# A change to a kernel

A Trainium2 kernel in raw Bass. Each change is traced through the code before it is run; then its result is given, and at the end why.

## The inputs

From the reference program:

~~~python
kernel_name = 'mk_macaron_d2_jaxref_r8_7617b0'
~~~

The reference program's inputs, by name, type and shape:

~~~text
L0_attn_x: float32 [4, 1024, 256]
L0_attn_wq: float32 [256, 256]
L0_attn_wk: float32 [256, 256]
L0_attn_wv: float32 [256, 256]
L0_attn_wo: float32 [256, 256]
L0_ffn_wq_gate: int32 [704, 256]
L0_ffn_s_gate: float32 [704]
L0_ffn_wq_up: int32 [704, 256]
L0_ffn_s_up: float32 [704]
L0_ffn_wq_down: int32 [256, 704]
L0_ffn_s_down: float32 [256]
L1_attn_W_qkv: float32 [256, 768]
L1_attn_W_o: float32 [256, 256]
L1_ffn_w_norm: float32 [256]
L1_ffn_w_router: float32 [256, 32]
L1_ffn_w_gate: float32 [32, 256, 176]
L1_ffn_w_up: float32 [32, 256, 176]
L1_ffn_w_down: float32 [32, 176, 256]
L1_ffn_sw_gate: float32 [256, 704]
L1_ffn_sw_up: float32 [256, 704]
L1_ffn_sw_down: float32 [704, 256]
L1_ffn_w_shared_gate: float32 [256, 1]
~~~

## The kernel

This version passes the check below. Parts that the changes do not touch are left out, as marked.

~~~python
import itertools
from contextlib import ExitStack
import concourse.bass as bass
from concourse import mybir
import numpy as np
F32 = mybir.dt.float32
BF16 = mybir.dt.bfloat16
F16 = mybir.dt.float16
I32 = mybir.dt.int32
U32 = mybir.dt.uint32
ALU = mybir.AluOpType
ACT = mybir.ActivationFunctionType
AX = mybir.AxisListType
P = 128
B, T, D = 4, 1024, 256
NTOK = B * T
NT = NTOK // P
TPB = T // P
KC = D // P
NH, HD = 16, 16
FF = 704
FB = -(-FF // P)
FM = (FB - 1) * P
FR = FF - FM
NE, TOPK, CAP, EF = 32, 4, 128, 176
EH = EF // 2
DEEP = 4
CT = 4
NCH = NT // CT
CW = CT * P
SUMS = 16
TRASH = P
# ... lines 33 to 38 stand in the diff
HLIFT = 2.0 ** -16
# ... lines 40 to 46 stand in the diff
NCONST = _at
NKEPT = CONST["spare"][1]
def hid(j):
    return min(P, FF - j * P)
def constants():
    c = np.zeros((P, NCONST), np.float32)
    p = np.arange(P)
    def put(name, a):
        lo, hi = CONST[name]
        c[:, lo:hi] = a.reshape(P, hi - lo)
# ... lines 57 to 63 stand in the diff
    put("token_hi", token // 64 + 1)
    put("token_lo", token % 64)
    put("spare", (NTOK + 64 + p)[:, None])
    slopes = (2.0 ** (-8.0 / np.arange(1, NH + 1, dtype=np.float32))).astype(np.float32)
    parts, rest = [], slopes.copy()
    for _ in range(3):
        part = (rest.view(np.uint32) & np.uint32(0xFFFF0000)).view(np.float32)
        parts.append(part)
        rest = rest - part
    rows = np.ones((P, NH, T), np.float32)
    rows[0:6] = np.stack(parts + parts, 0)[:, :, None]
    rows[6:9] = np.repeat(P * (np.arange(TPB) - TPB // 2), P)
    rows[9:12] = np.tile(p, TPB)
    halves = (np.ascontiguousarray(rows).view(np.uint32) >> 16).astype(np.uint16)
    put("rows", halves.reshape(P, NH * T).view(np.float32))
# ... lines 79 to 85 left out
    put("turns", np.tile(turns, (P // HD, 1, 1)))
    return c
class Core:
    def __init__(self, nc, ctx, dram):
        self.nc, self.dram, self.sems = nc, dram, []
        def sb(name, shape, dt=F32):
            return ctx.enter_context(nc.sbuf_tensor(name, shape, dt))
# ... lines 93 to 96 left out
        self.ident_b = sb("ident_b", [P, P], BF16)
        self.eps = sb("eps", [P, 2])
        self.rooted = sb("rooted", [P, 1])
    def first_weights(self, ctx):
# ... lines 101 to 104 left out
        self.hscale = ctx.enter_context(self.nc.sbuf_tensor("hscale", [P, FB, 2], F32))
        self.oscale = ctx.enter_context(self.nc.sbuf_tensor("oscale", [P, D], F32))
        self.wqkvT = ctx.enter_context(self.nc.sbuf_tensor("wqkvT", [P, KC, 3 * D], F32))
        self.woT = ctx.enter_context(self.nc.sbuf_tensor("woT", [P, KC, D], F32))
    def second_weights(self, ctx):
# ... lines 110 to 113 left out
        self.wqkvT = ctx.enter_context(self.nc.sbuf_tensor("wqkvT2", [P, KC, 3 * D], F32))
        self.woT = ctx.enter_context(self.nc.sbuf_tensor("woT2", [P, KC, D], F32))
# ... lines 116 to 121 left out
    def const(self, name):
        lo, hi = CONST[name]
        return self.consts[:, lo:hi]
def scope(core, ctx, start=START):
    nc = core.nc
    def sb(name, shape, dt=F32):
        return ctx.enter_context(nc.sbuf_tensor(name, shape, dt))
    def ps(name, shape, dt=F32):
        return ctx.enter_context(nc.psum_tensor(name, shape, dt))
    def sem(name, start=start):
        semaphore = nc.alloc_semaphore(name=name)
        if start:
            nc.sync.sem_inc(semaphore, start)
        core.sems.append(semaphore)
        return semaphore
    return sb, ps, sem
def prepare_phase(core):
    nc, dram = core.nc, core.dram
    with ExitStack() as ctx:
        sb, ps, sem = scope(core, ctx)
# ... lines 142 to 156 left out
        r_in, scaled, bned = sem("p_r_in"), sem("p_scaled"), sem("p_bned")
        tp = [ps(f"p_tp{i}", [P, 4, P]) for i in range(4)]
        c_in, s_in, w_in, x_in = sem("p_c_in"), sem("p_s_in", 0), sem("p_w_in"), [sem(f"p_x_in{b}") for b in range(B)]
        qg_in, qu_in, qd_in = sem("p_qg_in"), sem("p_qu_in"), sem("p_qd_in")
        deq, turned, kept = sem("p_deq"), sem("p_turned"), sem("p_kept")
        jobs = []
        for q, (src, dst) in enumerate(((fg, core.cgT), (fu, core.cuT))):
# ... lines 164 to 171 left out
        for w in range(4):
            dst = core.wqkvT if w < 3 else core.woT
# ... lines 174 to 180 left out
        with nc.Block() as block:
            @block.sync
            def _(sp):
# ... lines 184 to 197 left out
            def _(pool):
# ... lines 199 to 205 left out
            def _(act):
# ... lines 207 to 209 left out
                for n in range(len(jobs) // 4):
                    act.wait_ge(turned, START + n + 1)
                    for i in range(4):
                        _, rows, cols, dst = jobs[4 * n + i]
# ... lines 214 to 217 left out
            def _(dve):
# ... lines 219 to 221 left out
                nc.vector.tensor_copy(core.ident_b[:], core.const("ident"))
# ... lines 223 to 227 left out
                for j in range(FB):
                    r = hid(j)
                    nc.vector.tensor_scalar(fg[0:r, j, :], qg[0:r, j, :], ZERO_POINT, None, ALU.subtract).then_inc(deq, 1)
# ... lines 231 to 266 left out
            def _(pe):
                pe.wait_ge(c_in, START + 16)
                for n in range(len(jobs) // 4):
# ... lines 270 to 276 left out
                    for i in range(4):
                        src, rows, cols, _ = jobs[4 * n + i]
                        last = nc.tensor.transpose(tp[n % 4][0:cols, i, 0:rows], src, core.const("ident")[0:rows, 0:rows])
                    last.then_inc(turned, 1)
def ffn0_phase(core, tag):
    nc = core.nc
    START = 0
    with ExitStack() as ctx:
        sb, ps, sem = scope(core, ctx, START)
# ... lines 286 to 304 left out
        ident = core.const("ident")
        with nc.Block() as block:
            @block.tensor
            def _(pe):
# ... lines 309 to 352 left out
            def _(pool):
                def add(c, i):
# ... lines 355 to 367 left out
            def _(act):
# ... lines 369 to 377 left out
                def tanh(c, j):
# ... lines 379 to 382 left out
                    nc.scalar.activation(silu[0:r, j % 2, :], gate[0:r, j % 2, :], ACT.Tanh,
                                         scale=core.hscale[0:r, j, 0:1]).then_inc(silu_ready, 1)
# ... lines 385 to 395 left out
            def _(dve):
# ... lines 397 to 401 left out
                def mean_step(c, step):
                    if step == 0:
                        if c:
                            dve.wait_ge(normed, START + c * CT)
                        own = core.x[:, c * CT:(c + 1) * CT, :].rearrange("p i (a d) -> p i a d", a=SUMS)
# ... lines 407 to 492 left out
def mixture_phase(core, tag, load, final):
    nc, dram = core.nc, core.dram
    START = 0
    NR = NE + 1
    RT = 8
# ... lines 498 to 506 left out
    FIRST = NS * FB + 2
    per_slot = {}
    step, n = 0, FIRST
    while step < NE + LAG:
        k = min(2, NE + LAG - step)
        per_slot[slots[n]] = range(step, step + k)
        step, n = step + k, n + 1
# ... lines 514 to 524 left out
    with ExitStack() as ctx:
        sb, ps, sem = scope(core, ctx, START)
# ... lines 527 to 538 left out
        tri = sb(tag + "tri", [P, P], BF16)
# ... lines 540 to 553 left out
        before_ = sb(tag + "before", [P, 2, NE], BF16)
# ... lines 555 to 559 left out
        index = sb(tag + "index", [P, NE], I32)
# ... lines 561 to 588 left out
        ident = core.const("ident")
        with nc.Block() as block:
            @block.sync
            def _(sp):
# ... lines 593 to 649 left out
            def _(pool):
# ... lines 651 to 658 left out
                def add(e):
# ... lines 660 to 707 left out
            def _(pe):
# ... lines 709 to 840 left out
            def _(act):
# ... lines 842 to 907 left out
            def _(dve):
# ... lines 909 to 919 left out
                nc.vector.tensor_copy(tri[:], core.const("tri")).then_inc(setup, 1)
# ... lines 921 to 926 left out
                def hidden(c, j):
# ... lines 928 to 931 left out
                    nc.vector.scalar_tensor_tensor(out=silu2[0:r, j % 2, :], in0=silu[0:r, j % 2, :], scalar=1.0,
                                                   in1=bank[0:r, acc_bank(n), :], op0=ALU.add, op1=ALU.mult).then_inc(silu2_s, 1)
# ... lines 934 to 938 left out
                def residual(c, i):
# ... lines 940 to 942 left out
                    nc.vector.scalar_tensor_tensor(out=core.x[:, t, :], in0=bank[:, down_bank(c, i), 0:D], scalar=hgate[:, t:t + 1],
                                                   in1=core.x[:, t, :], op0=ALU.mult, op1=ALU.add).then_inc(x_done, 1)
# ... lines 945 to 950 left out
                def shift_logits(r):
# ... lines 952 to 957 left out
                    nc.vector.tensor_tensor(prob[:], lg[:, :, 0:NE], spread(lmax[:], 2, NE), ALU.subtract).then_inc(shifted, 1)
                def highest(r):
                    mine = hgate[:, r * RT:(r + 1) * RT]
                    dve.wait_ge(exp_s, START + 2 * r + 2)
                    nc.vector.tensor_scalar(mine, mine, 4.0, 4.0, ALU.mult, ALU.add).then_inc(gated, 1)
# ... lines 963 to 977 left out
                def count_experts(r):
# ... lines 979 to 981 left out
                    expert = spread(spread(core.const("expert"), 1, TOPK), 1, RT)
                    link(r, nc.vector.tensor_tensor(hot[:], expert, spread(topf[:], 3, NE), ALU.is_equal))
                    link(r, nc.vector.tensor_tensor(pairs[:], hot[:, :, 0:2, :], hot[:, :, 2:4, :], ALU.add))
                    nc.vector.tensor_tensor(mask[:], pairs[:, :, 0, :], pairs[:, :, 1, :], ALU.add).then_inc(masked, 1)
                def carry(r):
                    dve.wait_ge(masked, START + r + 1)
                    link(r, nc.vector.tensor_reduce(sums[:], mask[:].rearrange("p i e -> p e i"), AX.X, ALU.add))
                    if r:
                        nc.vector.tensor_tensor(before_[:, (r + 1) % 2, :], before_[:, r % 2, :], sums[:], ALU.add).then_inc(carried, 1)
                    else:
                        nc.vector.tensor_copy(before_[:, 1, :], sums[:]).then_inc(carried, 1)
                def locate(r):
# ... lines 994 to 996 left out
                    nc.vector.tensor_reduce(pos[:], hotr[:], AX.X, ALU.add).then_inc(pos_s, 1)
                def spot(r, half):
                    if r:
                        dve.wait_ge(tabled, START + (r - 1) * RT + (half + 1) * (RT // 2))
# ... lines 1001 to 1005 left out
                def list_experts():
                    dve.wait_ge(tabled, START + NS * RT)
                    nc.vector.tensor_scalar(free[:], table[:, 0, :], 0.0, None, ALU.is_equal)
                    nc.vector.tensor_scalar(place[:], table[:, 0, :], 64.0, -64.0, ALU.mult, ALU.add).then_inc(index_s, 1)
                    dve.wait_ge(index_s, START + 1)
                    nc.vector.tensor_tensor(place[:], place[:], table[:, 1, :], ALU.add).then_inc(index_s, 1)
                    dve.wait_ge(index_s, START + 2)
                    nc.vector.scalar_tensor_tensor(out=index[:], in0=free[:], scalar=core.const("spare"), in1=place[:],
                                                   op0=ALU.mult, op1=ALU.add).then_inc(index_s, 1)
                def expert_step(n):
                    e = n - 1
                    if 0 <= e < NE:
# ... lines 1018 to 1020 left out
                        nc.vector.scalar_tensor_tensor(out=e_silu2[:, e % 2, :], in0=e_silu[:, e % 2, :], scalar=1.0,
                                                       in1=e_gu[:, 0:EF], op0=ALU.add, op1=ALU.mult).then_inc(e_silu2_s, 1)
# ... lines 1023 to 1030 left out
                def finish(q):
# ... lines 1032 to 1034 left out
                    nc.vector.tensor_tensor(tiles, tiles, back_in[:, q % ROWS], ALU.add).then_inc(finished, 1)
# ... lines 1036 to 1079 left out
                if not final:
                    dve.wait_ge(stats, START + TPB // CT)
# ... lines 1082 to 1087 left out
    return u.to_broadcast(shape)
def attention_phase(core, tag, second):
    nc, dram = core.nc, core.dram
    START = 0
    W = 6 * HD + (6 if second else 0)
    WM = W + 3
    GH = 4
    NG = NH // GH
    BG = B * NG
    HALF = 512
    QH = T // HALF
    KPH = HALF // P
    VS = HD + 1
    SB = 3
    NJ = 8
# ... lines 1103 to 1108 stand in the diff
    C = len(chunks)
    AHEAD = (5 if second else 4) * C // U
    m_unit = next(u for u in range(U) if AHEAD + C * u // U >= C)
    y_unit = 2 + next(u for u in range(U) if units[u][0])
    y_late = 2
    def some(lo, hi):
        return [("chunk", s) for s in range(lo, min(hi, BG * C))]
    ahead_of_rows = ([("tokens", 0, n) for n in range(4)] + [("proj", 0, n) for n in range(NJ)]
                     + [("value", 0, n) for n in range(4)])
    between = {}
    for k in range(4):
        between[(16 + 4 * k) if second else (44 + 4 * k)] = ("tokens", 1, k)
        between[(31 + 4 * k) if second else (62 + 4 * k)] = ("value", 1, k)
    EARLY = 6 if second else 3
    for n in range(EARLY):
# ... lines 1124 to 1132 left out
    WIDE = len(opening) - 2 * SB
    closing = [("turn_y", BG - 1, 1)] + [(kind, B - 1, n) for kind, n in
               (("turn_o", 2), ("turn_o", 3), ("out", 2), ("out", 3))]
    def unit_of(kind, b, n):
        at = ((9, 14, 19, 24, 44, 49, 54, 59) if kind == "proj" else (28, 31, 34, 37))[n] * U // 16
        return (b - 1) * NG + at // U, at % U
    beside = {(n // U, n % U): some(C + AHEAD + C * n // U, C + AHEAD + C * (n + 1) // U) for n in range(BG * U)}
    for G in range(BG):
# ... lines 1141 to 1166 left out
    for n, x in enumerate(order):
        own = n % 5 if n < len(ahead_of_rows) else (n - len(ahead_of_rows) + 5) % 8 if n < WIDE else 5 + (n - WIDE) % SB
        banks[x], earlier[x], holder[own] = own, holder.get(own), x
    def freed_at(x):
        n = place[x]
        return START + (n_act[n] if x[0] in by_act else n + 1 - n_act[n])
    with ExitStack() as ctx:
        sb, ps, sem = scope(core, ctx, START)
# ... lines 1175 to 1178 left out
        R = sb(tag + "R", [P, HALF])
        parts = sb(tag + "parts", [P, 4, 3, HALF], BF16)
        QT = sb(tag + "QT", [WM, NH, T], BF16)
        KT = sb(tag + "KT", [WM, NH, T], BF16)
        V = sb(tag + "V", [P, TPB, NH, HD])
        Vg = sb(tag + "Vg", [P, NG, TPB, GH * VS + VW - VS])
        E = sb(tag + "E", [P, 2, GH, HALF])
        Ysb = sb(tag + "Ysb", [P, 2, HALF])
        rden = sb(tag + "rden", [P, 2, KPH, GH])
        mx = sb(tag + "mx", [P, 2, GH, TPB, 2])
        m = sb(tag + "m", [P, GH, TPB])
        mrest = sb(tag + "mrest", [P, GH, TPB])
        mparts = sb(tag + "mparts", [P, GH, 3, TPB], BF16)
        mT = sb(tag + "mT", [GH * 3 * TPB, P], BF16)
        yT = sb(tag + "yT", [P, 2, KC, 2 * P])
# ... lines 1194 to 1200 stand in the diff
        bank = ps(tag + "bank", [P, 8, HALF])
        ident, ident_b = core.const("ident"), core.ident_b
        names = ("root scales ones normed filled freed_dve freed_act "
                 "high rest mid split_s parted parted_dve rows_in v_group m_step m_rows scored exps pv y_kept y_step stats aggregated")
# ... lines 1205 to 1211 stand in the diff
            stats_rest, known_rest, root_rest = (sem(tag + n) for n in ("stats_rest", "known_rest", "root_rest"))
        written = [sem(f"{tag}written{s}") for s in range(4)]
        loaded = [sem(f"{tag}loaded{g}") for g in range(NG)]
        loaded_last = sem(tag + "loaded_last")
        def staged(b, n):
            if b == 0 and n >= 4:
                return y[:, 2 * (n - 4):2 * (n - 3), :].rearrange("p a d -> p (a d)"), E[:, 1, n - 4, :]
            return (E[:, 0, n, :], E[:, 1, n, :]) if b == 0 else (Z[:, n % 2, :], R[:])
        def slot(x):
            return bank[:, banks[x], :]
        def load_first(eng, n):
            eng.wait_ge(written[n], START + 16)
            dst, q, which = ((KT, 1, (1, 0, 2, 1, 0, 0)) if n < 2 else (QT, 0, (0, 0, 0, 1, 1, 2)))
            at_ = slice(n % 2 * HALF, (n % 2 + 1) * HALF)
# ... lines 1226 to 1229 left out
        with nc.Block() as block:
            @block.sync
            def _(sp):
# ... lines 1233 to 1235 left out
                if second:
                    sp.dma_start(QT[6 * HD:W], constant_rows(0, W - 6 * HD)).then_inc(rows_in, 16)
# ... lines 1238 to 1242 left out
                def write(b, n):
                    c, half = n // 2, n % 2
                    if b == 0 and n < 4:
                        sp.wait_ge(parted_dve, START + n + 1)
                    else:
                        sp.wait_ge(parted, START + b * NJ + n - 3)
                    dst = dram["parts"][b, 1 - c % 2, :, c // 2 * P:(c // 2 + 1) * P, half * HALF:(half + 1) * HALF]
                    sp.dma_start(dst.rearrange("s p t -> p s t"), parts[:, n % 4]).then_inc(written[n % 4], 16)
                def load(b, g):
                    for s in range(4):
                        sp.wait_ge(written[s], START + (2 * b + 1 + g // 2) * 16)
                    if b:
                        sp.wait_ge(scored, START + ((b - 1) * NG + g + 1) * 2 * U)
# ... lines 1256 to 1260 left out
                def rows(G):
                    sp.wait_ge(freed_dve, freed_at(("turn_m", G)))
                    for j in range(GH):
                        dst = QT[W:WM, G % NG * GH + j, :].rearrange("r (q c) -> r q c", c=P)
                        sp.dma_start(dst, mT[j * 3 * TPB:(j + 1) * 3 * TPB, :]).then_inc(m_rows, 16)
                write(0, 0)
                write(0, 1)
                load_first(sp, 0)
                write(0, 2)
                write(0, 3)
                load_first(sp, 2)
                load_first(sp, 3)
                load(0, 1)
                for n in range(4, NJ):
                    write(0, n)
                rows(0)
                load(0, 2)
                load(0, 3)
                todo = [(G * U + m_unit + 2, rows, (G + 1,)) for G in range(BG - 1)]
# ... lines 1280 to 1289 stand in the diff
            def _(pool):
                def split(b, n):
                    z, r = staged(b, n)
                    half, done, own = n % 2, b * NJ + n, b * NJ + n - 4
                    at_ = slice(half * HALF, (half + 1) * HALF)
                    p = parts[:, n % 4]
                    if second:
                        pool.wait_ge(freed_act, freed_at(("proj", b, n)))
                    else:
                        pool.wait_ge(shuffled, START + done + 1)
                        nc.gpsimd.tensor_tensor(z, z, turns[:, 0, at_], ALU.mult)
                        nc.gpsimd.tensor_tensor(r, r, turns[:, 1, at_], ALU.mult).then_inc(roped, 1)
                        pool.wait_ge(roped, START + 2 * own + 1)
                        nc.gpsimd.tensor_tensor(z, z, r, ALU.add).then_inc(roped, 1)
                        pool.wait_ge(roped, START + 2 * own + 2)
                    if b or n >= 4:
                        pool.wait_ge(written[n % 4], START + (done // 4) * 16)
                    nc.gpsimd.tensor_copy(p[:, 0], z).then_inc(split_s, 1)
                    pool.wait_ge(split_s, START + 3 * own + 1)
                    nc.gpsimd.tensor_tensor(z, z, p[:, 0], ALU.subtract).then_inc(split_s, 1)
                    pool.wait_ge(split_s, START + 3 * own + 2)
                    nc.gpsimd.tensor_copy(p[:, 1], z).then_inc(split_s, 1)
                    pool.wait_ge(split_s, START + 3 * own + 3)
                    nc.gpsimd.tensor_tensor(p[:, 2], z, p[:, 1], ALU.subtract).then_inc(parted, 1)
                def values(G):
                    b, g = G // NG, G % NG
                    pool.wait_ge(freed_act, freed_at(("value", b, 3)))
                    if b:
                        pool.wait_ge(pv, START + (G - NG + 1) * U)
                    dst = Vg[:, g, :, 0:GH * VS].rearrange("p k (j v) -> p k j v", j=GH)[:, :, :, 0:HD]
                    nc.gpsimd.tensor_copy(dst, V[:, :, g * GH:(g + 1) * GH, :]).then_inc(v_group, 1)
                pool.wait_ge(normed, START + TPB)
                nc.gpsimd.memset(Vg[:], 0.0).then_inc(ones, 1)
                pool.wait_ge(ones, START + 1)
                own = Vg[:, :, :, 0:GH * VS].rearrange("p g k (j v) -> p (g k) j v", j=GH)
                nc.gpsimd.memset(own[:, :, :, HD:VS], 1.0).then_inc(ones, 1)
# ... lines 1326 to 1345 stand in the diff
                    kind, out, before = x[0], slot(x), earlier[x]
                    if before:
                        pe.wait_ge(freed_act if before[0] in by_act else freed_dve, freed_at(before))
                    if kind == "chunk":
                        G, (j, qt, kh, w) = x[1] // C, chunks[x[1] % C]
# ... lines 1351 to 1366 stand in the diff
                                                   mparts[:].rearrange("p j r q -> p (j r q)"), ident_b[:])
                    elif kind == "turn_y":
                        pe.wait_ge(y_kept, START + x[1] * 2 + x[2] + 1)
                        for i in range(KPH):
                            last = nc.tensor.transpose(out[:, i * P:(i + 1) * P], Ysb[:, x[2], i * P:(i + 1) * P], ident)
                    elif kind == "tokens":
                        pe.wait_ge(normed, START + x[1] * TPB + 2 * x[2] + 2)
                        for i in range(2):
                            for k in range(KC):
                                last = nc.tensor.transpose(out[:, (k * 2 + i) * P:(k * 2 + i + 1) * P],
                                                           xn[:, (2 * x[2] + i) % 4, k * P:(k + 1) * P], ident)
                    elif kind == "proj":
                        c, half = x[2] // 2, x[2] % 2
                        pe.wait_ge(freed_act, freed_at(("tokens", x[1], 2 * half + 1)))
                        cols = slice(((1 - c % 2) * 2 + c // 2) * P, ((1 - c % 2) * 2 + c // 2 + 1) * P)
# ... lines 1382 to 1384 left out
                    elif kind == "value":
                        pe.wait_ge(freed_act, freed_at(("tokens", x[1], x[2])))
# ... lines 1387 to 1391 left out
                    elif kind == "turn_o":
                        pe.wait_ge(freed_dve, freed_at(("turn_y", x[1] * NG + NG - 1, x[2] // 2)))
                        for i in range(2):
                            for k in range(KC):
                                last = nc.tensor.transpose(out[:, (k * 2 + i) * P:(k * 2 + i + 1) * P],
                                                           y[:, 2 * x[2] + i, k * P:(k + 1) * P], ident)
                    else:
                        pe.wait_ge(freed_act, freed_at(("turn_o", x[1], x[2])))
                        for i in range(2):
                            for k in range(KC):
                                last = nc.tensor.matmul(out[:, i * D:(i + 1) * D], yT[:, x[2] % 2, k, i * P:(i + 1) * P],
                                                        core.woT[:, k, :], start=(k == 0), stop=(k == KC - 1))
                    last.then_inc(filled, 1)
                def score_pair(G, u, pair):
                    half, kt, c0 = units[u]
                    if G or u:
                        pe.wait_ge(exps, START + G * 2 * U + 2 * u - 1 + pair)
                    elif pair == 0:
                        for x in [x for x in opening if banks[x] < 5][-5:]:
                            pe.wait_ge(freed_act if x[0] in by_act else freed_dve, freed_at(x))
# ... lines 1412 to 1427 stand in the diff
                        pe.wait_ge(v_group, START + G + 1)
                    for j in range(GH):
                        last = nc.tensor.matmul(bank[VW * j:VW * (j + 1), 4, c0:HALF], Vg[:, G % NG, kt, VS * j:VS * j + VW],
                                                E[:, u % 2, j, c0:HALF], start=first, stop=final, tile_position=(0, VW * j))
                    last.then_inc(pv, 1)
                for x in opening:
                    fill(x)
                if not second:
                    pe.wait_ge(rows_in, START + 16)
                for G in range(BG):
                    pe.wait_ge(m_rows, START + (G + 1) * GH * 16)
                    for u in range(U):
                        score_pair(G, u, 0)
                        for x in beside[G, u][0:1]:
# ... lines 1442 to 1455 left out
            def _(act):
                nc.scalar.activation(core.rstd[:, 0:known], core.mv[:, 0:known, 1], ACT.Sqrt, bias=core.eps[:, 0:1]).then_inc(root, 1)
                def take(x):
# ... lines 1459 to 1462 left out
                    if kind == "tokens":
                        dst = xT[:, :, 2 * x[2] * P:2 * (x[2] + 1) * P]
                        last = nc.scalar.activation(dst, out.rearrange("p (k c) -> p k c", k=KC), ACT.Copy)
                    elif kind == "proj":
                        done = x[1] * NJ + x[2]
                        if x[1]:
                            act.wait_ge(parted, START + done - 5)
                        last = nc.scalar.activation(staged(x[1], x[2])[0], out, ACT.Copy, scale=HD ** -0.5 if x[2] // 2 % 2 else 1.0)
                    elif kind == "value":
                        if x[1]:
                            act.wait_ge(v_group, START + x[1] * NG)
# ... lines 1474 to 1478 left out
                    last.then_inc(freed_act, 1)
                def exp_pair(G, u, pair):
                    c0 = units[u][2]
                    if pair == 0 and (G or u > 1):
                        act.wait_ge(pv, START + G * U + u - 1)
                    if G == 0 and u == 1 and pair == 0 and not second:
                        act.wait_ge(roped, START + 8)
                    act.wait_ge(scored, START + G * 2 * U + 2 * u + pair + 1)
                    nc.scalar.activation(E[:, u % 2, 2 * pair:2 * pair + 2, c0:HALF], bank[:, 2 * pair:2 * pair + 2, c0:HALF],
                                         ACT.Exp).then_inc(exps, 1)
                def keep_y(G, half):
                    done = sum(1 for h, _, _ in units if h <= half)
                    act.wait_ge(pv, START + G * U + done)
                    if G:
                        act.wait_ge(filled, START + place["turn_y", G - 1, half] + 1)
                    nc.scalar.activation(Ysb[:, half, :], bank[:, 4, :], ACT.Copy).then_inc(y_kept, 1)
                def cast(n):
                    if second:
                        act.wait_ge(freed_act, freed_at(("proj", 0, n)))
                    else:
                        act.wait_ge(roped_dve, START + 2 * n + 2)
                    nc.scalar.activation(parts[:, n, 0], staged(0, n)[0], ACT.Copy).then_inc(high, 1)
                def cast_rest(n):
                    act.wait_ge(rest, START + n + 1)
                    nc.scalar.activation(parts[:, n, 1], staged(0, n)[0], ACT.Copy).then_inc(mid, 1)
# ... lines 1504 to 1516 left out
                if second:
                    act.wait_ge(known_rest, START + 1)
                    nc.scalar.activation(core.rstd[:, TPB:NT], core.mv[:, TPB:NT, 1], ACT.Sqrt, bias=core.eps[:, 0:1]).then_inc(root_rest, 1)
# ... lines 1520 to 1538 left out
            def _(dve):
# ... lines 1540 to 1542 left out
                def normalise(b, i):
# ... lines 1544 to 1546 left out
                    nc.vector.tensor_scalar(xn[:, i % 4, :], core.x[:, t, :], core.mv[:, t, 0:1], core.rstd[:, t:t + 1],
                                            ALU.subtract, ALU.mult).then_inc(normed, 1)
                def shuffle(b, n):
# ... lines 1550 to 1552 left out
                    dve.wait_ge(freed_act, freed_at(("proj", b, n)))
# ... lines 1554 to 1556 left out
                    half = [4, 5, 6, 7, 0, 1, 2, 3, 8, 9, 10, 11, 12, 13, 14, 15]
                    nc.vector.stream_shuffle(r, z, half + [16 + i for i in half]).then_inc(shuffled, 1)
                def turned(n):
# ... lines 1560 to 1567 left out
                    nc.vector.tensor_tensor(z, z, r, ALU.add).then_inc(roped_dve, 1)
                def middle(n):
                    dve.wait_ge(high, START + n + 1)
                    nc.vector.tensor_tensor(staged(0, n)[0], staged(0, n)[0], parts[:, n, 0], ALU.subtract).then_inc(rest, 1)
                def lower(n):
                    dve.wait_ge(mid, START + n + 1)
                    nc.vector.tensor_tensor(parts[:, n, 2], staged(0, n)[0], parts[:, n, 1], ALU.subtract).then_inc(parted_dve, 1)
                def maxima(G, step):
                    if step == 0:
                        dve.wait_ge(freed_dve, freed_at(("chunk", (G + 1) * C - 1)))
                        if G:
                            dve.wait_ge(filled, START + place["turn_m", G - 1] + 1)
                        nc.vector.tensor_reduce(m[:], mx[:, G % 2], AX.X, ALU.max).then_inc(m_step, 1)
                        return
                    dve.wait_ge(m_step, START + G * 5 + step)
                    if step == 1:
                        nc.vector.tensor_scalar(mparts[:, :, 0, :], m[:], -1.0, None, ALU.mult).then_inc(m_step, 1)
                    elif step == 2:
                        nc.vector.scalar_tensor_tensor(out=mrest[:], in0=m[:], scalar=-1.0, in1=mparts[:, :, 0, :],
                                                       op0=ALU.mult, op1=ALU.subtract).then_inc(m_step, 1)
                    elif step == 3:
                        nc.vector.tensor_copy(mparts[:, :, 1, :], mrest[:]).then_inc(m_step, 1)
                    else:
                        nc.vector.tensor_tensor(mparts[:, :, 2, :], mrest[:], mparts[:, :, 1, :], ALU.subtract).then_inc(m_step, 1)
                def take(x):
                    kind, out = x[0], slot(x)
                    if kind in by_act:
                        return
# ... lines 1596 to 1602 stand in the diff
                    elif kind == "turn_y":
                        G, half = x[1], x[2]
                        b, g = G // NG, G % NG
                        z = out.rearrange("p (i j v) -> p i j v", i=KPH, j=GH)
                        if G == 0 and half == 0:
                            dve.wait_ge(parted, START + 4)
                        if b and g == 0:
                            dve.wait_ge(filled, START + place["turn_o", b - 1, 2 * half + 1] + 1)
                        nc.vector.reciprocal(rden[:, half], z[:, :, :, HD]).then_inc(y_step, 1)
                        dve.wait_ge(y_step, START + G * 2 + half + 1)
                        dst = y[:, half * KPH:(half + 1) * KPH, g * GH * HD:(g + 1) * GH * HD].rearrange("p i (j d) -> p i j d", d=HD)
                        nc.vector.tensor_tensor(dst, z[:, :, :, 0:HD], spread(rden[:, half], 3, HD), ALU.mult).then_inc(freed_dve, 1)
                    else:
                        b, n = x[1], x[2]
                        tiles = core.x[:, b * TPB + 2 * n:b * TPB + 2 * n + 2, :]
                        nc.vector.tensor_tensor(tiles, out.rearrange("p (i d) -> p i d", d=D), tiles, ALU.add).then_inc(freed_dve, 1)
                        if n:
                            statistics(b, n - 1)
                        if n == 3:
                            statistics(b, 3)
                            aggregate(b)
                def statistics(b, n):
                    dve.wait_ge(freed_dve, freed_at(("out", b, n)))
                    for i in range(2):
                        nc.vector.bn_stats(bn8[:, 2 * n + i, :], core.x[:, b * TPB + 2 * n + i, :]).then_inc(stats, 1)
                def aggregate(b):
                    dve.wait_ge(stats, START + (b + 1) * TPB)
                    for i in range(TPB):
                        last = nc.vector.bn_aggr(core.mv[:, b * TPB + i, :], bn8[:, i, :])
                    last.then_inc(aggregated, 1)
                    dve.wait_ge(aggregated, START + b + 1)
                for i in range(TPB):
# ... lines 1635 to 1642 stand in the diff
                    shuffle(0, n)
                    turned(n)
                    if n:
                        middle(n - 1)
                    if n > 1:
                        lower(n - 2)
                middle(3)
                lower(2)
                lower(3)
                if second:
                    for t in range(TPB, NT):
                        last = nc.vector.bn_stats(bnr[:, t - TPB, :], core.x[:, t, :])
                    last.then_inc(stats_rest, 1)
                    dve.wait_ge(stats_rest, START + 1)
                    for t in range(TPB, NT):
# ... lines 1658 to 1661 left out
                if second:
                    dve.wait_ge(root_rest, START + 1)
                    nc.vector.reciprocal(core.rstd[:, TPB:NT], core.rstd[:, TPB:NT]).then_inc(scales, 1)
# ... lines 1665 to 1681 left out
                for G in range(BG):
                    b, g = G // NG, G % NG
                    for u in range(U):
                        step = 0 if u == m_unit and G + 1 < BG else 5
# ... lines 1686 to 1708 left out
def program(nc, dram):
    nc.disable_value_cache = True
    with ExitStack() as ctx:
        ctx.enter_context(nc.allow_non_contiguous_dma(reason="per-channel scales, once"))
        core = Core(nc, ctx, dram)
        dram["xn"] = nc.dram_tensor("normalised", (NTOK + TRASH, D + NE), F32, kind="Internal").ap()
        dram["acc"] = nc.dram_tensor("acc", (NTOK + TRASH, D), F32, kind="Internal").ap()
        dram["parts"] = nc.dram_tensor("parts", (B, 2, 3, D, T), BF16, kind="Internal").ap()
# ... lines 1717 to 1733 left out
def kernel(**inputs):
# ... lines 1735 to 1741 left out
    for name, a in arrays.items():
        dram[name[3:]] = nc.dram_tensor(name, a.shape, mybir.dt.from_np(a.dtype), kind="ExternalInput").ap()
    dram["out"] = nc.dram_tensor("out_0", OUT_SHAPE, F32, kind="ExternalOutput").ap()
# ... lines 1745 to 1747 left out
~~~

## The check

Each version is built for the chip and then run in the instruction-level simulator with its race detector on. The run must end, and the outputs must be finite and agree with the reference within bounds. A version can fail by a data race, a semaphore race, a deadlock, NaN or inf, wrong values, a read of memory that it has not written, or a refusal by the build. The simulator fills memory that was never written with NaN and refuses most reads of bytes that still belong to an earlier tile. The race detector takes semaphore waits and drains, with what follows from them, as order. Queue order serves between TensorE's matmuls and transposes, except in the row-tile case below; on another engine it does not order a compute instruction's write after an earlier compute instruction's read, whatever the distance. It also counts as data races, when nothing orders them, two engines on one PSUM bank and 32-partition quadrant, reads included; two matmuls from different row tiles of one tiling mode into one bank and quadrant; and two Pool instructions in which different Q7 cores both read or both write the same 16 partitions, the cores being counted from each operand's start partition. A wait on an engine's compute instruction covers its earlier compute instructions. Most reads of SBUF or PSUM bytes last written under another tensor's name are refused, padding included.

## Change 1, to the kernel above

~~~diff
--- before.py
+++ after.py
@@ -33,6 +33,7 @@
 ZERO_POINT = 128.0
 LN_EPS, RMS_EPS = 1e-5, 1e-6
 NEG = -1e30
+LOWEST = -3.0e38
 VW = 32
 ROPE = HD // 2
 LIFT = 1024.0
@@ -40,7 +41,7 @@
 START = 1
 CONST = {}
 _at = 0
-for _name, _w in (("ident", P), ("tri", P), ("mask_qk", P), ("mask_kq", P), ("expert", NE),
+for _name, _w in (("ident", P), ("tri", P), ("mask_qk", P), ("expert", NE),
                   ("iota", P), ("token_hi", NT), ("token_lo", NT), ("spare", 1), ("rows", NH * T // 2), ("turns", 2 * T)):
     CONST[_name] = (_at, _at + _w)
     _at += _w
@@ -57,7 +58,6 @@
     put("ident", np.eye(P))
     put("tri", (p[:, None] < p[None, :]) * 1.0)
     put("mask_qk", np.where(p[None, :] > p[:, None], NEG, 0.0))
-    put("mask_kq", np.where(p[:, None] > p[None, :], NEG, 0.0))
     put("expert", np.tile(np.arange(NE), (P, 1)))
     token = p[:, None] + P * np.arange(NT)[None, :]
     put("iota", np.tile(np.arange(P), (P, 1)))
@@ -1103,6 +1103,7 @@
     units = [(h, kt, max(0, kt - KPH * h) * P if second else 0)
              for h in range(QH) for kt in range(KPH * (h + 1) if second else TPB)]
     U = len(units)
+    diagonal = [u for u in range(U) if second and units[u][1] >= KPH * units[u][0]]
     chunks = [(j, qt, kh, min(HALF, (qt + 1) * P - kh * HALF) if second else HALF)
               for h in range(QH) for j in range(GH) for qt in range(h * KPH, (h + 1) * KPH) for kh in range(2)
               if not second or (qt + 1) * P > kh * HALF]
@@ -1194,7 +1195,7 @@
         bn8 = sb(tag + "bn8", [P, TPB, 6])
         known = TPB if second else NT
         if second:
-            masks = sb(tag + "masks", [P, 2, P], BF16)
+            causal = sb(tag + "causal", [P, HALF], BF16)
             bnr = sb(tag + "bnr", [P, NT - TPB, 6])
         else:
             turns = sb(tag + "turns", [P, 2, T])
@@ -1205,7 +1206,7 @@
         (root, scales, ones, normed, filled, freed_dve, freed_act, high, rest, mid, split_s, parted, parted_dve, rows_in, v_group, m_step, m_rows, scored, exps, pv, y_kept, y_step, stats,
          aggregated) = (sem(tag + n) for n in names.split())
         if second:
-            masked = sem(tag + "masked")
+            masked, cut = sem(tag + "masked"), sem(tag + "cut")
         else:
             t_in, shuffled, roped, roped_dve = (sem(tag + n) for n in ("t_in", "shuffled", "roped", "roped_dve"))
         if second:
@@ -1280,10 +1281,10 @@
                 for b in range(1, B):
                     for n in range(NJ):
                         G, u = unit_of("proj", b, n)
-                        todo.append((2 * n if b == 1 and n < min(EARLY, 4) else G * U + u + 4, write, (b, n)))
+                        todo.append((2 * n if b == 1 and n < min(EARLY, 4) else G * U + u + (6 if second else 4), write, (b, n)))
                     for g in range(NG):
                         G, u = unit_of("proj", b, 3 if g < 2 else 7)
-                        todo.append((max(G * U + u + 5, ((b - 1) * NG + g + 1) * U, G * U + m_unit + 3), load, (b, g)))
+                        todo.append((max(G * U + u + (7 if second else 5), ((b - 1) * NG + g + 1) * U, G * U + m_unit + 3), load, (b, g)))
                 for _, step, which in sorted(todo, key=lambda x: x[0]):
                     step(*which)
             @block.gpsimd
@@ -1326,20 +1327,63 @@
                 pool.wait_ge(ones, START + 2)
                 if not second:
                     pool.wait_ge(t_in, START + 16)
+                def part_step(b, n, step):
+                    z, own = staged(b, n)[0], b * NJ + n - 4
+                    p = parts[:, n % 4]
+                    if step == 0:
+                        pool.wait_ge(freed_act, freed_at(("proj", b, n)))
+                        pool.wait_ge(written[n % 4], START + ((b * NJ + n) // 4) * 16)
+                        nc.gpsimd.tensor_copy(p[:, 0], z).then_inc(split_s, 1)
+                        return
+                    pool.wait_ge(split_s, START + 3 * own + step)
+                    if step == 1:
+                        nc.gpsimd.tensor_tensor(z, z, p[:, 0], ALU.subtract).then_inc(split_s, 1)
+                    elif step == 2:
+                        nc.gpsimd.tensor_copy(p[:, 1], z).then_inc(split_s, 1)
+                    else:
+                        nc.gpsimd.tensor_tensor(p[:, 2], z, p[:, 1], ALU.subtract).then_inc(parted, 1)
+                def cut_pair(G, u, pair):
+                    c0 = units[u][2]
+                    pool.wait_ge(exps, START + G * 2 * U + 2 * u + pair + 1)
+                    block_ = E[:, u % 2, 2 * pair:2 * pair + 2, c0:c0 + P]
+                    nc.gpsimd.affine_select(block_, block_, [[0, 2], [1, P]], ALU.is_ge, 0.0, base=0, channel_multiplier=-1).then_inc(cut, 1)
                 for n in range(4, NJ):
                     split(0, n)
                     if n > 4:
                         values(n - 5)
-                for b in range(B):
-                    values(b * NG + 3)
-                    if b + 1 < B:
-                        for n in range(4):
-                            split(b + 1, n)
-                        values(b * NG + 4)
-                        values(b * NG + 5)
-                        for n in range(4, NJ):
-                            split(b + 1, n)
-                        values(b * NG + 6)
+                if second:
+                    values(3)
+                    for n in range(4):
+                        split(1, n)
+                    todo = []
+                    for G in range(BG):
+                        for u in diagonal:
+                            for pair in (0, 1):
+                                todo.append((G * U + u + 0.1 * pair, cut_pair, (G, u, pair)))
+                    for b in range(1, B):
+                        for n in range(4 if b == 1 else 0, NJ):
+                            G, u = unit_of("proj", b, n)
+                            first = (1 + 4 * (n - 4)) if b == 1 and n < EARLY else G * U + u + 1
+                            for step in range(4):
+                                todo.append((first + step + 0.5, part_step, (b, n, step)))
+                        last = (b - 1) * NG * U
+                        todo.append((last + unit_of("value", 1, 3)[0] * U + unit_of("value", 1, 3)[1] + 2.7, values, (b * NG,)))
+                        todo.append((last + unit_of("value", 1, 3)[0] * U + unit_of("value", 1, 3)[1] + 4.7, values, (b * NG + 1,)))
+                        todo.append((last + 3 * U + 2.7, values, (b * NG + 2,)))
+                        todo.append((last + 4 * U + 2.7, values, (b * NG + 3,)))
+                    for _, step, which in sorted(todo, key=lambda x: x[0]):
+                        step(*which)
+                else:
+                    for b in range(B):
+                        values(b * NG + 3)
+                        if b + 1 < B:
+                            for n in range(4):
+                                split(b + 1, n)
+                            values(b * NG + 4)
+                            values(b * NG + 5)
+                            for n in range(4, NJ):
+                                split(b + 1, n)
+                            values(b * NG + 6)
             @block.tensor
             def _(pe):
                 def fill(x):
@@ -1351,16 +1395,12 @@
                         b, h = G // NG, G % NG * GH + j
                         if x[1] == 0 and second:
                             pe.wait_ge(rows_in, START + 32)
-                            pe.wait_ge(masked, START + 1)
                         if x[1] % C == 0:
                             pe.wait_ge(loaded[G % NG], START + ((b + 1) * 12 + (6 if G % NG == 0 else 0)) * 16)
                         if G == 0 and qt == KPH and j == kh == 0:
                             pe.wait_ge(loaded_last, START + 6 * 16)
-                        diag = second and qt * P < kh * HALF + w <= (qt + 1) * P
                         last = nc.tensor.matmul(out[:, 0:w], QT[0:W, h, qt * P:(qt + 1) * P], KT[0:W, h, kh * HALF:kh * HALF + w],
-                                                start=True, stop=not diag)
-                        if diag:
-                            last = nc.tensor.matmul(out[:, w - P:w], ident_b[:], masks[:, 0, :], start=False, stop=True)
+                                                start=True, stop=True)
                     elif kind == "turn_m":
                         pe.wait_ge(m_step, START + (x[1] + 1) * 5)
                         last = nc.tensor.transpose(out[0:GH * 3 * TPB].bitcast(BF16)[:, 0:P],
@@ -1412,16 +1452,15 @@
                     for j in (2 * pair, 2 * pair + 1):
                         h = G % NG * GH + j
                         out = bank[:, j, c0:HALF]
-                        diag = second and kt >= KPH * half
                         last = nc.tensor.matmul(out, KT[:, h, kt * P:(kt + 1) * P],
-                                                QT[:, h, half * HALF + c0:(half + 1) * HALF], start=True, stop=not diag)
-                        if diag:
-                            last = nc.tensor.matmul(out[:, 0:P], ident_b[:], masks[:, 1, :], start=False, stop=True)
+                                                QT[:, h, half * HALF + c0:(half + 1) * HALF], start=True, stop=True)
                     last.then_inc(scored, 1)
                 def pv_unit(G, u):
                     half, kt, c0 = units[u]
                     first, final = u == 0 or units[u - 1][0] != half, u == U - 1 or units[u + 1][0] != half
                     pe.wait_ge(exps, START + G * 2 * U + 2 * u + 2)
+                    if u in diagonal:
+                        pe.wait_ge(cut, START + 2 * (G * len(diagonal) + diagonal.index(u) + 1))
                     if first and (G or half):
                         pe.wait_ge(y_kept, START + G * 2 + half)
                     if u == 0:
@@ -1596,7 +1635,12 @@
                     dve.wait_ge(filled, START + place[x] + 1)
                     if kind == "chunk":
                         j, qt, kh, w = chunks[x[1] % C]
-                        nc.vector.tensor_reduce(mx[:, x[1] // C % 2, j, qt, kh:kh + 1], out[:, 0:w], AX.X, ALU.max).then_inc(freed_dve, 1)
+                        dst = mx[:, x[1] // C % 2, j, qt, kh:kh + 1]
+                        if second and qt * P < kh * HALF + w <= (qt + 1) * P:
+                            nc.vector.tensor_tensor_reduce(out=out[:, 0:w], in0=out[:, 0:w], in1=causal[:, HALF - w:HALF], scale=1.0,
+                                                           scalar=LOWEST, op0=ALU.add, op1=ALU.max, accum_out=dst).then_inc(freed_dve, 1)
+                        else:
+                            nc.vector.tensor_reduce(dst, out[:, 0:w], AX.X, ALU.max).then_inc(freed_dve, 1)
                     elif kind == "turn_m":
                         dve.wait_ge(m_rows, START + x[1] * GH * 16)
                         nc.vector.tensor_copy(mT[:], out[0:GH * 3 * TPB].bitcast(BF16)[:, 0:P]).then_inc(freed_dve, 1)
@@ -1635,8 +1679,9 @@
                     normalise(0, i)
                 if second:
                     nc.vector.memset(mx[:], NEG)
-                    nc.vector.tensor_copy(masks[:, 0, :], core.const("mask_qk"))
-                    nc.vector.tensor_copy(masks[:, 1, :], core.const("mask_kq")).then_inc(masked, 1)
+                    nc.vector.memset(causal[:, 0:HALF - P], 0.0).then_inc(masked, 1)
+                    nc.vector.tensor_copy(causal[:, HALF - P:HALF], core.const("mask_qk")).then_inc(masked, 1)
+                    dve.wait_ge(masked, START + 2)
                 else:
                     dve.wait_ge(t_in, START + 16)
                 for n in range(4):
~~~

### Trace

1. Hunks in order.
 - `LOWEST = -3.0e38` is added. `mask_kq` leaves `CONST` and `constants()`.
 - `diagonal` lists the units with `kt >= KPH*half`.
 - `masks [P,2,P]` becomes `causal [P,HALF]` BF16, and the semaphore `cut` joins `masked`.
 - The sync `todo` keys move by two units in the second phase.
 - Pool gains `part_step`, `cut_pair` and a sorted work list.
 - `fill` and `score_pair` lose the mask matmuls and the `masked` wait. `pv_unit` gains a `cut` wait.
 - `take` uses `tensor_tensor_reduce` on diagonal chunks. The setup fills `causal`.

2. Space: `masks` took 512 bytes per partition and `causal` takes 1024, while the removed constant column block was 512 bytes. The growth is nil to small. The printed uses of `mask_kq` are all removed.

3. Units for `second`: QH = 2 and KPH = 4, so half 0 gives u = 0..3 with c0 = 0, 128, 256, 384. Half 1 gives kt = 0..7 at u = 4..11, with c0 = 0 up to kt = 4 and then 128, 256, 384. U is 12 and `diagonal` is [0,1,2,3,8,9,10,11]. For u = 9, kt is 5, c0 is 128, and the block E[..., 128:256] holds queries 640..767 against keys 640..767. That is the right diagonal block.

4. Does `affine_select` keep the right triangle? The pattern `[[0, 2], [1, P]]` with `channel_multiplier=-1` and `ALU.is_ge` keeps column minus partition >= 0, meaning key <= query. That agrees with the removed mask, which set NEG where p[:, None] > p[None, :]. The operand is SBUF, as Pool requires.

5. Are the three accesses to E ordered? ACT writes and increments `exps`. Pool waits `exps >= G*24 + 2u + pair + 1`. PE waits `cut >= 2*(G*8 + index + 1)`: at G = 0, u = 0 the value is 2, at G = 3, u = 8 it is 2*(24+4+1) = 58, and at G = 15, u = 11 it is 256. Pool's keys put the cuts in (G, u, pair) order, so each count covers both of its pairs. ACT rewrites slot u % 2 only after `pv >= G*U + u - 1`, and that increment follows the matmuls that waited for the cut. The chain is closed.

6. Row maxima: the chunk matmul now has `start=True, stop=True`, and DVE waits on `filled` before touching the bank. For qt = 5, kh = 1, w = min(512, 768-512) = 256. The test 640 < 768 <= 768 holds and `causal[:, 256:512]` has zeros on the first 128 columns and `mask_qk` on the last 128. For qt = 5, kh = 0, w = 512 and 640 < 512 is false, so the plain reduction runs. One input is PSUM and one SBUF, within VectorE's limit of one PSUM tensor input. The in-place PSUM output is fp32. `freed_dve` is attached to this instruction, so PE's reuse of the bank waits for it.

7. `causal` and `mx` setup: `masked` rises by 1 after each of two writes, and `dve.wait_ge(masked, START + 2)` precedes the chunks. The earlier memset of `mx` is covered by a wait on a later instruction of the same engine.

8. Could Pool's new order deadlock? Cuts of units 0 and on stand behind `split(1, n)` for n < 4. Those need `freed_act` for proj (1,0..3); EARLY = 6 and the write keys 0, 2, 4, 6 fit early projections, but the filling of `opening` is left out. Later, proj (2,0) sits at 9*12//16 = 6, so step 0 has key offset 7.5, after the cuts of earlier units. Proj (2,2) is 14 units in and its Z slot was finished near offset 10.5.

9. Value copies: `values(4)` falls at 37*12//16 = 27 plus 2.7, needing `pv >= 12`, long met. `values(6)` falls at 38.7 needing `pv >= 36`, and `values(7)` at 50.7 needing 48. PE at G = 7 is reached at unit 84. For sync, write (2,0) at offset 12 follows `part_step` 3 at offset 10.5. No cycle appears in the printed lines.

10. What does ACT's Exp now see above the diagonal? The removed matmul added -1e30 to bank before the exponential. Now the raw score minus the row maximum goes in, and the maximum excludes future keys through `causal`. The second phase has six extra rows (`W = 6*HD + 6`): slopes in `rows[0:6]` against positions in `rows[6:12]`. The score therefore carries +slope*key position.

11. Size of that term: slope of head 0 is 2**(-0.5) = 0.7071. In a diagonal block the key may stand 127 after the query, worth 89.80 over the query's own key. An offset of 126 gives 89.10 and 125 gives 88.39. ln of the fp32 maximum is 88.72. Query 0 has only key 0 as its allowed key, so its maximum is its own score; at key 127 the exponent is 89.80 plus the difference of two query-key products, and overflow needs only that difference above -1.08.

12. How often is that met? The farthest entry occurs once and the next twice in each of 8 diagonal blocks, in 4 batches: 32 and 64 entries. Other queries' maxima may exceed their own key's score, which lowers some of them, but products near or above zero difference reach inf. The next head's slope is 0.5, worth at most 63.5, so only head 0 is concerned. The product spread depends on the drawn inputs, which are not printed; avoiding inf in every entry looks unlikely.

13. Does inf get past the cut? The overflowed entries satisfy key > query, so `affine_select` writes 0.0 over them before PE reads E. A select, unlike a multiply by zero, leaves no NaN, so the output would stay finite. The inf still stands in E as ACT's result and as Pool's input, on the way.

14. Weighing: ordering, the mask geometry and the counts close. The remaining danger is the exponential over unmasked future keys with a positive position slope, which reaches inf on head 0 before Pool removes it. If a non-finite intermediate counts, the run ends there; if only outputs count, the cut cleans it and the version would be expected to pass. The forecast is inf on the way, with substantial doubt.

Verdict before the run: it produces NaN or inf (chance of passing: 45 in 100).

### Result

The version produced NaN or inf.

~~~text
NonfiniteError: dt.float32@a5_bank_set+1024:[[4096, 128], [1, 1024]]_acted has 5 nonfinite elements, 0.003814697265625%
~~~

## Trying a fix

Steps 10 and 14 found it: `ACT.Exp` overflows on unmasked future keys. Offset 1024 and width 1024 name banks 2 and 3, pair 1 with `c0` 0, so step 11's limit to head 0 is too narrow. Scores need masking before `Exp`; `causal` transposed through `ident_b` supplies that.

~~~diff
--- before.py
+++ after.py
@@ -1396,4 +1396,5 @@
                         if x[1] == 0 and second:
                             pe.wait_ge(rows_in, START + 32)
+                            pe.wait_ge(masked, START + 2)
                         if x[1] % C == 0:
                             pe.wait_ge(loaded[G % NG], START + ((b + 1) * 12 + (6 if G % NG == 0 else 0)) * 16)
@@ -1454,5 +1455,7 @@
                         out = bank[:, j, c0:HALF]
                         last = nc.tensor.matmul(out, KT[:, h, kt * P:(kt + 1) * P],
-                                                QT[:, h, half * HALF + c0:(half + 1) * HALF], start=True, stop=True)
+                                                QT[:, h, half * HALF + c0:(half + 1) * HALF], start=True, stop=u not in diagonal)
+                        if u in diagonal:
+                            last = nc.tensor.matmul(out[:, 0:P], causal[:, HALF - P:HALF], ident_b[:], start=False, stop=True)
                     last.then_inc(scored, 1)
                 def pv_unit(G, u):
~~~

Each future key receives -1e30 before `ACT.Exp`, whatever the data, and the later cut writes zero over zero. `masked` reaches 2 before DVE takes any chunk, so the wait can be met, and no tile is added. The chunk matmuls stay unmasked. The remaining risk is what the early stop hid: Pool's sorted work list, `affine_select` in place and the moved sync keys. Those counts closed in the trace, which favours a pass. Chance of passing: 84 in 100.

The patched version passed the check.

The run confirms that masking before `ACT.Exp` cures the fault, in the simulator; the patched version was not run on a chip. "Step 11's limit to head 0 is too narrow" is false: the limit is drawn in step 12, and it names the wrong head. Head 0 has slope 2**-8, and heads 14 and 15 carry the steepest slopes. The patch gives up the mask-free `score_pair`. `cut_pair` and the `cut` wait remain, now without need. The maxima through `causal` are kept.

## Why change 1 failed

The check fails a version by NaN or inf, and the message shows that this takes in a non-finite result of `ACT.Exp`, even where a later instruction would overwrite it. Before the change, the mask matmul in `score_pair` put -1e30 on every future key before Exp, so the row maximum bounded what was left.

The slopes are `2.0 ** (-8.0 / np.arange(1, NH + 1))`, so they rise with the head. Head 15 has 0.7071 and head 14 has 0.691; over 127 positions they add 89.80 and 87.75, against 88.72 for ln of the fp32 maximum. Both are in pair 1 of their group, so one or both are the likely source.

Whether a chip is harmed is unclear: the select should overwrite the inf before `pv_unit` reads E.

The trace in hindsight. The forecast was right. Step 10 decided it and steps 11 and 12 sized it, with the heads wrong.

- Step 11, "slope of head 0 is 2**(-0.5)", is false: head 0 has 2**-8, and head 15 has 0.7071.
- Step 12, "The next head's slope is 0.5, worth at most 63.5, so only head 0 is concerned", is false: the next steepest is head 14, whose 87.75 is 0.97 below 88.72, so a small product difference can overflow it too.

Step 14, "reaches inf on head 0", is false for the same reason: the largest exponent that the slope adds on head 0 is 127/256, about 0.5. The doubt in step 14 is settled by the failing run. The size of the product differences was a guess in step 12. Step 8 rested in part on the left-out filling of `opening`; the patched version keeps Pool's new order and ran to its end, which bears out that step.

To carry over. When a mask moves from before an fp32 exponential to after it while the row maximum still excludes the masked keys, bound the largest masked exponent, with every term that enters the score, against 88.72. Where a term differs by head, as the slope does here, compute it from its formula for each head.
